# A change to a kernel

A Trainium2 kernel in raw Bass. Each change is traced through the code before it is run; then its result is given, and at the end why.

## The inputs

From the reference program:

~~~python
kernel_name = 'mk_seq_postln_d1_jaxref_r8_83b021'
~~~

The reference program's inputs, by name, type and shape:

~~~text
L0_attn_embeddings: float32 [8, 512, 128]
L0_attn_W_Q: float32 [128, 128]
L0_attn_W_K: float32 [128, 128]
L0_attn_W_V: float32 [128, 128]
L0_ffn_gate_w: float32 [128, 8]
L0_ffn_gate_b: float32 [8]
L0_ffn_w1: float32 [8, 128, 512]
L0_ffn_b1: float32 [8, 512]
L0_ffn_w2: float32 [8, 512, 128]
L0_ffn_b2: float32 [8, 128]
L0_ffn_ln_g: float32 [128]
L0_ffn_ln_b: float32 [128]
~~~

## The kernel

This version passes the check below. Parts that the changes do not touch are left out, as marked.

~~~python
from contextlib import ExitStack
import concourse.bass as bass
from concourse import mybir
F32 = mybir.dt.float32
F16 = mybir.dt.float16
BF16 = mybir.dt.bfloat16
I32 = mybir.dt.int32
U32 = mybir.dt.uint32
U8 = mybir.dt.uint8
ALU = mybir.AluOpType
ACT = mybir.ActivationFunctionType
AX = mybir.AxisListType
P = 128
GROUPS = (4, 4)
UNROLL = 16
LAG = 2
TEMPERATURE = 0.9
EPS = 1e-5
WSCALE = 64.0
MASKED = -1e30
RSQRT_MAGIC = float(0x5F3759DF)
def moe_block(nc, emb, W_Q, W_K, W_V, gate_w, gate_b, w1, b1, w2, b2, ln_g, ln_b, out):
    B, S, D = emb.shape
    E, _, F = w1.shape
    TB = S // P
    NT = B * TB
    N = NT * P
    FC = F // P
    TOPK = 2
    SCALE = float(D) ** -0.5
    assert D == P and TB == 4 and sum(GROUPS) == B and E == 8 and GROUPS[0] == E // 2
    group_tiles, group_first, group_b0 = [], [], []
    for g, nb in enumerate(GROUPS):
# ... lines 34 to 36 left out
    J = sum(group_tiles)
    BODIES = -(-J // UNROLL)
    LAST = J - (BODIES - 1) * UNROLL
    JP = BODIES * UNROLL
    PREFILL = JP // B
    assert JP % B == 0
    SPLIT = group_first[1] // UNROLL
    ROW = D + 2
    GATE, BACK = D, D + 1
    slots = nc.dram_tensor("slots", [JP * P, ROW], F32, kind="Internal").ap()
    returned = nc.dram_tensor("returned", [TOPK * N + JP * P, D], F32, kind="Internal").ap()
    ctx = ExitStack()
    with ctx:
        def sb(name, shape, dt=F32):
            return ctx.enter_context(nc.sbuf_tensor(name, shape, dt))
        def sem(name):
            return ctx.enter_context(nc.semaphore(name))
# ... lines 54 to 56 left out
        mask = sb("mask", [P, P], BF16)
        before = sb("before", [P, P], F16)
        ones_h = sb("ones_h", [P, P], F16)
        ones = sb("ones", [P, 64])
        unused = sb("unused", [P, 1])
        expert_id = sb("expert_id", [P, E])
        wscale = sb("wscale", [P, 1])
        tile_start = sb("tile_start", [1, max(group_tiles)])
        wq, wk, wv = (sb(n, [P, D]) for n in ("wq", "wk", "wv"))
        wqkT = sb("wqkT", [P, 2 * D])
# ... lines 67 to 72 left out
        OFF = [P * i * (i + 1) // 2 for i in range(TB + 1)]
# ... lines 74 to 97 left out
        NG = max(GROUPS) * TB * TOPK
# ... lines 99 to 107 left out
        HB = 4
        passed = sb("passed", [1, max(group_tiles), E])
        passed_n = sb("passed_n", [1, max(group_tiles)])
        expert_of = sb("expert_of", [1, LAG + J + 2], I32)
        rows = sb("rows", [P, TOPK, NT, ROW])
        W = 2 * F
        wf = sb("wf", [P, 2, W])
        PART = 2 * W + P
        experts = sb("experts", [P, E * PART], F16)
        BW, LO = F + D, 32
# ... lines 118 to 127 left out
        SETS = [(t0, t0 + n * TB // 2, g) for g, n in enumerate(GROUPS)
                for t0 in (group_b0[g] * TB, group_b0[g] * TB + n * TB // 2)]
        TA = group_b0[1] * TB
        SUM_FROM = BODIES - 2
        assert TA == UNROLL
        pair = [rows[:, k, :, 0:D] for k in range(TOPK)]
        sum_stats = sb("sum_stats", [P, NT, 6])
        sum_moments = sb("sum_moments", [P, NT, 2])
        sum_var, sum_tmp = sb("sum_var", [P, NT]), sb("sum_tmp", [P, NT])
        sum_rstd, sum_shift = sb("sum_rstd", [P, NT]), sb("sum_shift", [P, NT])
        bank = [ctx.enter_context(nc.psum_tensor(f"bank{i}", [P, 512], F32)) for i in range(8)]
# ... lines 139 to 141 left out
        def prefix_psum(g):
            return (A1, S01)[g][:, 0:2 * TOPK * GROUPS[g] * TB * E]
        const_ready = sem("const_ready")
        ones_ready = sem("ones_ready")
# ... lines 146 to 188 left out
        NCONST, FIRST_CONST = 14, 7
        UNITS = 3
        UNIT = [(0, 1), (2,), (3,)]
        block = ctx.enter_context(nc.Block())
        emb_t = emb.rearrange("b (t p) d -> b p t d", p=P)
        def halves_of(b):
            return rows[:].bitcast(F16)[:, 0, bass.ds(b * TB, TB), :]
        def load_pair(engine, i, t0, t1):
            for k in range(TOPK):
                engine.dma_start(pair[k][:, t0:t1, :],
                                 returned[k * N + t0 * P:k * N + t1 * P, :].rearrange("(t p) d -> p t d", p=P)).then_inc(pair_loaded[i], 16)
        def wf_chunks(k):
            return wf[:, k, :].rearrange("p (c d) -> p c d", d=P)
        def chunks(e, low):
            return experts[:, bass.ds(e * PART, 2 * W)].rearrange("p (c k d) -> p c k d", k=2, d=P)[:, :, low, :]
        @block.sync
        def _(sp):
            def batch(x, b):
                return x[b] if isinstance(b, int) else x[bass.ds(b, 1)].rearrange("a p t d -> (a p) t d")
            def prefill(b):
                sp.dma_start(slots[bass.ds(b * (PREFILL * P), PREFILL * P), :].rearrange("(j p) w -> p j w", p=P),
                             y[:, bass.ds(b * PREFILL, PREFILL), :]).then_inc(prefilled, 16)
            def keep_x1(b):
                sp.wait_ge(xn_ready, b + 1)
                sp.dma_start(x1[:, bass.ds(b * TB, TB), :], xn[:]).then_inc(x1_kept, 16)
            def copy_rows(b, group):
                tiles = bass.ds(b * TB, TB)
                sp.wait_ge(halves_ready, b + 1)
                sp.dma_start(rows[:, 1, tiles, 0:D], rows[:, 0, tiles, 0:D]).then_inc(rows_copied[group], 16)
            def load_x_in(b):
                sp.wait_ge(xT_psum, b)
                sp.dma_start(x_in[:], batch(emb_t, b)).then_inc(x_in_loaded, 16)
            def load_x_res(b):
                sp.wait_ge(attn_read, b)
                sp.dma_start(x_res[:], batch(emb_t, b)).then_inc(x_res_loaded, 16)
            def load_experts(pair):
                for k in range(2):
                    e = 2 * pair + k
                    if not isinstance(e, int) or e >= 2:
                        sp.wait_ge(wl_ready, e - 1)
                    sp.dma_start(wf[:, k, 0:F], w1[bass.ds(e, 1)].rearrange("a p f -> (a p) f")).then_inc(ew_loaded[k], 16)
                    sp.dma_start(wf[:, k, F:W].rearrange("p (c d) -> p c d", c=FC),
                                 w2[bass.ds(e, 1)].rearrange("a (c p) d -> p (a c) d", p=P)).then_inc(ew_loaded[k], 16)
            def beside_step(b, group, experts=False):
                load_x_in(b + 2)
                if experts:
                    load_experts(b)
                keep_x1(b - 1)
                prefill(b)
                load_x_res(b + 1)
                copy_rows(b - 1, group)
# ... lines 240 to 256 left out
            with sp.Fori(1, E // 2) as b:
                beside_step(b, 0, experts=True)
            for b in range(E // 2, GROUPS[0] + 1):
                beside_step(b, 0)
# ... lines 261 to 270 left out
            for g in range(len(GROUPS)):
                sp.wait_ge(dispatched[g], 16 * TOPK * GROUPS[g] * TB)
                i0, i1 = ((0, SPLIT), (SPLIT, BODIES))[g]
                def load_meta(i):
                    sp.dma_start(slot_meta[:, bass.ds(i * UNROLL, UNROLL), :],
                                 slots[bass.ds(i * (UNROLL * P), UNROLL * P), GATE:ROW]
                                 .rearrange("(j p) w -> p j w", p=P)).then_inc(meta_loaded, 16)
                def slot_loads(i, first=False):
                    if not first:
                        sp.wait_ge(meta_loaded, 16 * i)
                        load_meta(i)
                    first_slot = i * (UNROLL * P) if isinstance(i, int) else sp.snap(i * (UNROLL * P))
                    for s in range(UNROLL):
                        if not first:
                            sp.wait_ge(slotT_psum, i * UNROLL + (s - HB + 1))
                            sp.sem_inc(wait_held, 1)
                        elif s >= HB:
                            sp.wait_ge(slotT_psum, s - HB + 1)
                        if isinstance(i, int) and i == SUM_FROM and s == LAG:
                            sp.wait_ge(y_returned[0], 16 * group_tiles[0])
                            for n, (t0, t1, _) in enumerate(SETS[0:2]):
                                load_pair(sp, n, t0, t1)
                        sp.dma_start(slot_x[:, s % HB, :], slots[bass.ds(first_slot + s * P, P), 0:D]).then_inc(slot_loaded[s % HB], 16)
                        if first and s == 1:
                            load_meta(0)
                            copy_rows(B - 1, 1)
                if i0 == 0:
                    slot_loads(0, first=True)
                    i0 = 1
                with sp.Fori(i0, min(i1, SUM_FROM)) as i:
# ... lines 301 to 319 left out
        def _(pe):
            def transpose_x(b):
                pe.wait_ge(x_in_loaded, (b + 1) * 16)
                if not isinstance(b, int) or b:
                    pe.wait_ge(v_ready, b)
                for t in range(TB):
                    m = nc.tensor.transpose(A0[:, t * P:(t + 1) * P], x_in[:, t, :], ident[:])
                m.then_inc(xT_psum, 1)
            def project_g(b):
                pe.wait_ge(xT_ready, b + 1)
                nc.tensor.matmul(A0[:], mqk[:], xT[:], start=True, stop=True).then_inc(g_psum, 1)
            def project_v(b):
                pe.wait_ge(g_ready, b + 1)
                for t in range(TB):
                    m = nc.tensor.matmul(A0[:, t * P:(t + 1) * P], xT[:, t * P:(t + 1) * P], wv[:], start=True, stop=True)
                m.then_inc(v_psum, 1)
            def scores(b):
                pe.wait_ge(g_ready, b + 1)
                if not isinstance(b, int) or b:
                    pe.wait_ge(probs_ready, b * UNITS)
                for u in range(UNITS):
                    for i in UNIT[u]:
                        nc.tensor.matmul(score[i], gT[:, i * P:(i + 1) * P], xT[:, 0:(i + 1) * P], start=True, stop=False)
                        m = nc.tensor.matmul(score[i][:, i * P:(i + 1) * P], ident_b[:], mask[:], start=False, stop=True)
                    m.then_inc(scores_psum, 1)
            def transpose_probs(b, u):
                bk = (T0, T1, T0)[u]
                pe.wait_ge(probs_ready, b * UNITS + (u + 1))
                if u == 2:
                    pe.wait_ge(pT_ready, b * UNITS + 1)
                elif u == 0 and (not isinstance(b, int) or b):
                    pe.wait_ge(pT_ready, b * UNITS)
                o0 = OFF[UNIT[u][0]]
# ... lines 353 to 357 left out
            def weigh_values(b, u):
                pe.wait_ge(pT_ready, b * UNITS + (u + 1))
                if u == 0:
                    pe.wait_ge(v_ready, b + 1)
                    if not isinstance(b, int) or b:
                        pe.wait_ge(attn_read, b)
                for i in UNIT[u]:
# ... lines 365 to 370 left out
            def transpose_xn(b):
                pe.wait_ge(xn_ready, b + 1)
                if not isinstance(b, int) or b:
                    pe.wait_ge(logits_read, b)
                for t in range(TB):
                    m = nc.tensor.transpose(A1[:, t * P:(t + 1) * P], xn[:, t, :], ident[:])
                m.then_inc(xnT_psum, 1)
            def gate(b):
                pe.wait_ge(xnT_ready, b + 1)
                for t in range(TB):
                    m = nc.tensor.matmul(A1[:, t * E:(t + 1) * E], xnT[:, t * P:(t + 1) * P], gw[:], start=True, stop=True)
                m.then_inc(logits_psum, 1)
            def step(b, first=False, last=False, routes=False):
                if not last:
                    transpose_x(b + 1)
                transpose_probs(b, 0)
                transpose_probs(b, 1)
                if not last:
                    project_g(b + 1)
                if routes:
# ... lines 391 to 395 left out
                weigh_values(b, 2)
                if not last:
                    project_v(b + 1)
                if routes:
                    pe.wait_ge(route_read, 1)
                if not first:
                    transpose_xn(b - 1)
                if not last:
                    scores(b + 1)
                if not first:
                    gate(b - 1)
            def prefix_sums(g):
                pe.wait_ge(chosen_ready, group_b0[g] + GROUPS[g])
                t0, n = group_b0[g] * TB, GROUPS[g] * TB
                picked = chosen[:, :, t0:t0 + n, :].rearrange("p k t e -> p k (t e)")
                for k, weights in enumerate((before, ones_h)):
                    where = prefix_psum(g).rearrange("p (i k c) -> p i k c", i=2, k=TOPK)[:, k, :, :]
                    m = nc.tensor.matmul(where, weights[:], picked, start=True, stop=True)
                m.then_inc(route_psum, 1)
            pe.wait_ge(const_ready, FIRST_CONST)
# ... lines 416 to 419 left out
            pe.wait_ge(wT_ready, 1)
            nc.tensor.matmul(A1[:, 2 * P:3 * P], wqkT[:, 0:P], wqkT[:, P:2 * P], start=True, stop=True).then_inc(m_psum, 1)
            pe.wait_ge(m_ready, 1)
            pe.wait_ge(small_loaded, 64)
# ... lines 424 to 426 left out
            ROUTE_AT = group_b0[1] + 1
            step(0, first=True)
            with pe.Fori(1, ROUTE_AT) as b:
                step(b)
            step(ROUTE_AT, routes=True)
            with pe.Fori(ROUTE_AT + 1, B - 1) as b:
                step(b)
            step(B - 1, last=True)
            transpose_xn(B - 1)
            gate(B - 1)
# ... lines 437 to 442 left out
            def transpose_slots(i, s):
                pe.wait_ge(slot_loaded[s % HB], i * (UNROLL // HB * 16) + (s // HB + 1) * 16)
                src = slot_x[:, s % HB, :].bitcast(F16)
                dst = psT[s % 2][:, 0:P].bitcast(F16)
                for k in range(2):
                    m = nc.tensor.transpose(dst[:, k * P:(k + 1) * P], src[:, k * D:(k + 1) * D], ident_h[:])
                m.then_inc(slotT_psum, 1)
            def of_expert(col, n, offset):
                return experts[:].bitcast(U8)[:, 2 * col:][:, bass.ds(offset, 2 * n)].bitcast(F16)
            def expand(i, s, e):
                pe.wait_ge(slotT_ready, i * UNROLL + (s + 1))
                xh, xl = slot_xT[:, s % 2, 0:P], slot_xT[:, s % 2, P:2 * P]
                picked = of_expert(2 * W, P, e)
                for c in range(FC):
                    o = psH[s % 2][:, c * P:(c + 1) * P]
                    high, low = of_expert(2 * c * P, P, e), of_expert((2 * c + 1) * P, P, e)
                    nc.tensor.matmul(o, high, xh, start=True, stop=False)
                    nc.tensor.matmul(o, high, xl, start=False, stop=False)
                    nc.tensor.matmul(o, low, xh, start=False, stop=False)
                    m = nc.tensor.matmul(o, bias[:, c * P:(c + 1) * P], picked, start=False, stop=True)
                m.then_inc(h_psum, 1)
            def contract(j, s, e):
                pe.wait_ge(h_split, j + 1)
                both, main = psY[s % HB][:, 0:2 * D], psY[s % HB][:, 0:D]
                for c in range(FC):
                    col, rows_c = 2 * (F + c * D), slice(c * P, (c + 1) * P)
                    if c == FC - 1:
                        nc.tensor.matmul(main, of_expert(2 * W, P, e), bias[:, F:BW], start=False, stop=False)
                        nc.tensor.matmul(main, hl[:, s % HB, rows_c], of_expert(col, D, e), start=False, stop=False)
                    m = nc.tensor.matmul(both, hh[:, s % HB, rows_c], of_expert(col, 2 * D, e), start=(c == 0), stop=(c == FC - 1))
                    if c < FC - 1:
                        nc.tensor.matmul(main, hl[:, s % HB, rows_c], of_expert(col, D, e), start=False, stop=False)
                m.then_inc(y_psum, 1)
            def expert_numbers(first, n):
                _, e = nc.values_load_multi_w_load_instructions(expert_of[0:1, bass.ds(first, n)],
                                                                engines=[mybir.EngineType.PE], min_val=0, max_val=E - 1,
                                                                skip_runtime_bounds_check_because="assign() computes 0 .. E - 1")
                return [pe.snap(x * (2 * PART)) for x in e]
            def body(i, first=False, last=False):
                e = expert_numbers(i * UNROLL, UNROLL + LAG)
                tiles = LAST if last else UNROLL
                for s in range(tiles):
                    if s < tiles - 1:
                        transpose_slots(i, s + 1)
                    elif not last:
                        transpose_slots(i + 1, 0)
                    if first and s == LAG + 2:
                        pe.wait_ge(attn_read, B)
                    if first and s == LAG + 3:
                        pe.wait_ge(route_read, 2)
                    if not first or s >= LAG:
                        contract(i * UNROLL + s - LAG, (s - LAG) % UNROLL, e[s])
                    expand(i, s, e[s + LAG])
                    if first and s == 0:
                        prefix_sums(1)
            transpose_slots(0, 0)
            body(0, first=True)
            with pe.Fori(1, SPLIT) as i:
                body(i)
            pe.wait_ge(numbers_ready, 2)
            with pe.Fori(SPLIT, BODIES - 1) as i:
                body(i)
            body(BODIES - 1, last=True)
            e = expert_numbers(J, LAG)
            for s in range(LAG):
                contract(J - LAG + s, (J - LAG + s) % UNROLL, e[s])
        @block.scalar
        def _(act):
            def copy_g(b):
                act.wait_ge(g_psum, b + 1)
                nc.scalar.activation(gT[:], A0[:], ACT.Copy).then_inc(g_ready, 1)
            def copy_v(b):
                act.wait_ge(v_psum, b + 1)
                nc.scalar.activation(v[:].rearrange("p t d -> p (t d)"), A0[:], ACT.Copy).then_inc(v_ready, 1)
            def copy_xnT(b):
                act.wait_ge(xnT_psum, b + 1)
                nc.scalar.activation(xnT[:], A1[:], ACT.Copy).then_inc(xnT_ready, 1)
            def copy_probsT(b, u):
                act.wait_ge(pT_psum, b * UNITS + (u + 1))
                a, n = OFF[UNIT[u][0]], OFF[UNIT[u][-1] + 1] - OFF[UNIT[u][0]]
                nc.scalar.activation(probsT[:, a:a + n], (T0, T1, T0)[u][:, 0:n], ACT.Copy).then_inc(pT_ready, 1)
            def normalise_x(b, first=False):
                act.wait_ge(rstd_ready, b + 1)
                if not first:
                    act.wait_ge(x1_kept, b * 16)
                    act.wait_ge(halves_ready, b)
                for t in range(TB):
                    m = nc.scalar.activation(xn[:, t, :], z[:, t, :], ACT.Identity, bias=shift[:, t:t + 1], scale=rstd[:, t:t + 1])
                m.then_inc(xn_ready, 1)
                act.wait_ge(xn_ready, b + 1)
                nc.scalar.activation(halves_of(b)[:, :, 0:D], xn[:], ACT.Copy).then_inc(high_ready, 1)
            def exponentials(b):
                for u in range(UNITS):
                    act.wait_ge(negmax_ready, b * UNITS + (u + 1))
                    for i in UNIT[u]:
                        col = bass.ds(b * TB + i, 1)
                        m = nc.scalar.activation(probs[:, OFF[i]:OFF[i + 1]], score[i], ACT.Exp,
                                                 bias=negmax[:, col], accum_out=rowsum[:, col])
                    m.then_inc(probs_ready, 1)
            def copy_xT(b):
                act.wait_ge(xT_psum, b + 1)
                nc.scalar.activation(xT[:], A0[:], ACT.Copy).then_inc(xT_ready, 1)
            def weights_high(e, k):
                act.wait_ge(ws_ready, e + 1)
                nc.scalar.activation(chunks(e, 0), wf_chunks(k), ACT.Copy).then_inc(wh_ready, 1)
            def step(b, first=False, last=False, pair=None, routes=False):
                if not last:
                    copy_xT(b + 1)
                copy_probsT(b, 0)
                copy_probsT(b, 1)
                if not last:
                    copy_g(b + 1)
                if pair is not None:
                    weights_high(2 * pair, 0)
                    weights_high(2 * pair + 1, 1)
# ... lines 558 to 560 left out
                if not first:
                    normalise_x(b - 1, first=isinstance(b, int) and b == 1)
                if not last:
                    copy_v(b + 1)
                if not first:
                    copy_xnT(b - 1)
                if not last:
                    exponentials(b + 1)
            def gate_exp(g):
                t0, n = group_b0[g] * TB, GROUPS[g] * TB
                act.wait_ge(chosen_ready, group_b0[g] + GROUPS[g])
                nc.scalar.activation(egap[:, t0:t0 + n], gap[:, t0:t0 + n], ACT.Exp,
                                     scale=1.0 / TEMPERATURE).then_inc(egap_ready, 1)
# ... lines 574 to 582 left out
            exponentials(0)
            step(0, first=True)
            ROUTE_AT = group_b0[1] + 1
            step(1, pair=0)
            with act.Fori(2, E // 2 + 1) as b:
                step(b, pair=b - 1)
            step(ROUTE_AT, routes=True)
            with act.Fori(ROUTE_AT + 1, B - 1) as b:
                step(b)
            step(B - 1, last=True)
            normalise_x(B - 1)
            copy_xnT(B - 1)
            def normalise(i, second, first=0, end=TB * 2):
                t0 = SETS[i][0]
                act.wait_ge(moments_ready[i], second + 1)
                for t in range(t0 + first, t0 + end):
                    m = nc.scalar.activation(pair[second][:, t, :], pair[0][:, t, :], ACT.Identity,
                                             bias=sum_shift[:, t:t + 1], scale=sum_rstd[:, t:t + 1])
                m.then_inc(res_ready[i] if second else normed[i], 1)
            def copy_slots(j, s):
                act.wait_ge(slotT_psum, j + 1)
                nc.scalar.activation(slot_xT[:, s % 2, :], psT[s % 2][:, 0:P].bitcast(F16), ACT.Copy).then_inc(slotT_ready, 1)
            def gelu(j, s):
                act.wait_ge(h_psum, j + 1)
                nc.scalar.activation(h[:, s % 2, :], psH[s % 2][:], ACT.Gelu, scale=1.0 / WSCALE).then_inc(gelu_ready, 1)
            def weigh_low(j, s):
                nc.scalar.activation(y_low[:, s % HB, :], psY[s % HB][:, D:2 * D], ACT.Copy,
                                     scale=slot_meta[:, bass.ds(j, 1), 0:1].rearrange("p a d -> p (a d)")).then_inc(y_low_ready, 1)
            def body(i, first=False, last=False):
                act.wait_ge(meta_loaded, (i + 1) * 16)
                tiles = LAST if last else UNROLL
                for s in range(tiles):
                    if s < tiles - 1 or not last:
                        copy_slots(i * UNROLL + (s + 1), s + 1)
                    gelu(i * UNROLL + s, s)
                    if not first or s >= LAG:
                        weigh_low(i * UNROLL + (s - LAG), (s - LAG) % UNROLL)
                    if last and s >= LAST - 2:
                        q = 2 * (s - LAST + 2)
                        normalise(0, 0, q, q + 2)
            copy_slots(0, 0)
            gate_exp(1)
            nc.scalar.activation(unused[:], ones[:, 0:1], ACT.Gelu)
            body(0, first=True)
            with act.Fori(1, BODIES - 1) as i:
                body(i)
            body(BODIES - 1, last=True)
            for s in range(LAG):
                act.wait_ge(y_psum, J - LAG + s + 1)
                weigh_low(J - LAG + s, (J - LAG + s) % UNROLL)
            normalise(0, 0, 4, 6)
            normalise(1, 0)
# ... lines 635 to 639 left out
            normalise(2, 1, 4, 6)
        @block.vector
        def _(dve):
            def maxima(b):
                for u in range(UNITS):
                    dve.wait_ge(scores_psum, b * UNITS + (u + 1))
                    for i in UNIT[u]:
                        m = nc.vector.reduce_max(negmax[:, bass.ds(b * TB + i, 1)], score[i], AX.X, negate=True)
                    m.then_inc(negmax_ready, 1)
            def residual(b):
                dve.wait_ge(attn_psum, b + 1)
                nc.vector.reciprocal(rinv[:], rowsum[:, bass.ds(b * TB, TB)])
                dve.drain()
                dve.wait_ge(x_res_loaded, (b + 1) * 16)
                if not isinstance(b, int) or b:
                    dve.wait_ge(xn_ready, b)
                for t in range(TB):
                    m = nc.vector.scalar_tensor_tensor(out=z[:, t, :], in0=O[:, t * P:(t + 1) * P], scalar=rinv[:, t:t + 1],
                                                       in1=x_res[:, t, :], op0=ALU.mult, op1=ALU.add)
                m.then_inc(attn_read, 1)
            def rsqrt_step(i, r, variance, tmp):
                v = nc.vector
                if i == 0:
                    v.tensor_scalar(r.bitcast(I32), variance.bitcast(I32), -0.5, RSQRT_MAGIC, ALU.mult, ALU.add)
                elif i in (1, 5):
                    v.tensor_tensor(tmp, r, r, ALU.mult)
                elif i == 2:
                    v.tensor_tensor(tmp, tmp, variance, ALU.mult)
                elif i == 3:
                    v.scalar_tensor_tensor(out=tmp, in0=tmp, scalar=-10.0 / 3.0, in1=tmp, op0=ALU.add, op1=ALU.mult)
                elif i == 4:
                    v.scalar_tensor_tensor(out=r, in0=tmp, scalar=5.0, in1=r, op0=ALU.add, op1=ALU.mult)
                elif i == 6:
                    v.scalar_tensor_tensor(out=tmp, in0=tmp, scalar=-0.5 * 0.375 ** 3, in1=variance, op0=ALU.mult, op1=ALU.mult)
                else:
                    v.scalar_tensor_tensor(out=r, in0=tmp, scalar=1.5 * 0.375, in1=r, op0=ALU.add, op1=ALU.mult)
            def norm_and_choose(b, norm=True, choose=True):
                v = nc.vector
                c = b - 1
                ctiles = bass.ds(c * TB, TB)
                if norm:
                    dve.wait_ge(attn_read, b + 1)
                    for t in range(TB):
                        v.bn_stats(stats[:, t, :], z[:, t, :])
                if choose:
                    dve.wait_ge(logits_psum, b)
                    v.tensor_tensor(logits[:], A1[:, 0:TB * E].rearrange("p (t e) -> p t e", t=TB),
                                    gb[:].rearrange("p (a e) -> p a e", a=1).broadcast_to([P, TB, E]), ALU.add).then_inc(logits_read, 1)
                dve.drain()
                if norm:
                    for t in range(TB):
                        v.bn_aggr(moments[:, t, :], stats[:, t, :])
                if choose:
                    for t in range(TB):
                        v.max(top[:, t, :], logits[:, t, :])
                dve.drain()
                if norm:
                    v.tensor_scalar(var[:].rearrange("p (t a) -> p t a", a=1), moments[:, :, 1:2], EPS, None, ALU.add)
                if choose:
                    for t in range(TB):
                        v.max_index(topi[:, t, :], top[:, t, :], logits[:, t, :])
                    v.tensor_tensor(gap[:, ctiles].rearrange("p (t a) -> p t a", a=1), top[:, :, 1:2], top[:, :, 0:1], ALU.subtract)
                dve.drain()
                if norm:
                    rsqrt_step(0, rstd[:], var[:], square[:])
                if choose:
                    for k in range(TOPK):
                        m = v.tensor_tensor(chosen[:, k, ctiles, :],
                                            expert_id[:].rearrange("p (a e) -> p a e", a=1).broadcast_to([P, TB, E]),
                                            topi[:, :, k:k + 1].broadcast_to([P, TB, E]), ALU.is_equal)
                    m.then_inc(chosen_ready, 1)
                if norm:
                    for i in range(1, 8):
                        dve.drain()
                        rsqrt_step(i, rstd[:], var[:], square[:])
                    dve.drain()
                    v.scalar_tensor_tensor(out=shift[:].rearrange("p (t a) -> p t a", a=1), in0=moments[:, :, 0:1], scalar=-1.0,
                                           in1=rstd[:].rearrange("p (t a) -> p t a", a=1), op0=ALU.mult, op1=ALU.mult).then_inc(rstd_ready, 1)
            def low_halves(b):
                dve.wait_ge(high_ready, b + 1)
                x_high, x_low = halves_of(b)[:, :, 0:D], halves_of(b)[:, :, D:2 * D]
                nc.vector.tensor_tensor(x_low, xn[:], x_high, ALU.subtract).then_inc(halves_ready, 1)
            def step(b, first=False, last=False):
                residual(b)
                if not last:
                    maxima(b + 1)
                if not first:
                    low_halves(b - 1)
                norm_and_choose(b, choose=not first)
            def split_biases():
                dve.wait_ge(bias_loaded, 64)
                v, low = nc.vector, slice(LO, LO + E)
                v.tensor_scalar(bias_f[low, :], bias_f[low, :], WSCALE, None, ALU.mult).then_inc(bias_ready, 1)
                v.tensor_scalar(bias[0:E, :], bias_f[0:E, :], WSCALE, None, ALU.mult).then_inc(bias_ready, 1)
                dve.wait_ge(bias_ready, 2)
                v.tensor_copy(bias_t[low, :], bias_f[low, :]).then_inc(bias_ready, 1)
                dve.wait_ge(bias_ready, 3)
                v.tensor_tensor(bias[low, :], bias_f[low, :], bias_t[low, :], ALU.subtract).then_inc(bias_ready, 2)
            ROUTE_LINKS = 14
            def assign_link(g, q):
                v = nc.vector
                t0, n, nt, j0 = group_b0[g] * TB, GROUPS[g] * TB, group_tiles[g], LAG + group_first[g]
                m, w = TOPK * n, TOPK * n * E
                by_row = "p (a e) -> p a e"
                place_, gate_p, q_ = place[:, 0:m, :], p1[:, t0:t0 + n], egap[:, t0:t0 + n]
                if q == 0:
                    dve.wait_ge(route_psum, g + 1)
                    v.tensor_copy(counts[:, 0:2 * w], prefix_psum(g)).then_inc(route_read, 1)
                elif q == 1:
                    total = counts[:, w:2 * w].rearrange("p (m e) -> p m e", e=E)
                    for e in range(E):
                        v.tensor_tensor_scan(running[:, 1:1 + m, e], ones[:, 0:m], total[:, :, e], 0.0, ALU.mult, ALU.add)
                elif q == 2:
                    v.tensor_tensor(place_, counts[:, 0:w].rearrange("p (m e) -> p m e", e=E), running[:, 0:m, :], ALU.add)
                    v.tensor_scalar(padded_i[:], running[:, m, :], float(P - 1), None, ALU.add)
                elif q == 3:
                    v.tensor_scalar(padded_i[:], padded_i[:], -P, None, ALU.bitwise_and)
                elif q == 4:
                    v.tensor_copy(padded[:], padded_i[:])
                elif q == 5:
                    v.tensor_tensor_scan(ends[:], ones[:, 0:E], padded[:], 0.0, ALU.mult, ALU.add)
                elif q == 6:
                    v.tensor_tensor(base[:], ends[:], padded[:], ALU.subtract)
                elif q == 7:
                    v.tensor_tensor(place_, place_, base[:].rearrange(by_row, a=1).broadcast_to([P, m, E]), ALU.add)
                elif q == 8:
                    for k in range(TOPK):
                        place_k = place[:, k * n:(k + 1) * n, :]
                        v.tensor_tensor(place_k, place_k, chosen[:, k, t0:t0 + n, :], ALU.mult)
                    dve.wait_ge(egap_ready, g + 1)
                    v.tensor_scalar(gate_p, q_, WSCALE, WSCALE, ALU.mult, ALU.add)
                elif q == 9:
                    v.reciprocal(gate_p, gate_p)
                    v.tensor_reduce(slot_f[:, 0:m], place_, AX.X, ALU.add)
                elif q == 10:
                    v.tensor_copy(rows[:, 0, t0:t0 + n, GATE], gate_p)
                    v.tensor_tensor(rows[:, 1, t0:t0 + n, GATE], gate_p, q_, ALU.mult)
                    v.tensor_scalar(slot_of[:, g, 0:m], slot_f[:, 0:m], float(group_first[g] * P), None,
                                    ALU.add).then_inc(dispatch_ready, 1)
                elif q == 11:
                    v.tensor_tensor(passed[:, 0:nt, :],
                                    tile_start[:, 0:nt].rearrange("p (t a) -> p t a", a=1).broadcast_to([1, nt, E]),
                                    ends[0:1, :].rearrange(by_row, a=1).broadcast_to([1, nt, E]), ALU.is_ge)
                elif q == 12:
                    v.tensor_reduce(passed_n[:, 0:nt], passed[:, 0:nt, :], AX.X, ALU.add)
                else:
                    v.tensor_scalar(expert_of[:, j0:j0 + nt], passed_n[:, 0:nt], float(E - 1), None, ALU.min).then_inc(numbers_ready, 1)
            nc.vector.memset(running[:, 0, :], 0.0)
            nc.vector.memset(ones[:], 1.0).then_inc(ones_ready, 1)
            dve.wait_ge(ones_ready, 1)
            maxima(0)
            ROUTE_AT = group_b0[1] + 1
            dve.wait_ge(small_loaded, 64)
            dve.wait_ge(const_ready, NCONST)
            split_biases()
            step(0, first=True)
            with dve.Fori(1, ROUTE_AT) as b:
                step(b)
            for q in range(ROUTE_LINKS):
                assign_link(0, q)
                dve.drain()
            with dve.Fori(ROUTE_AT, B - 1) as b:
                step(b)
            step(B - 1, last=True)
            low_halves(B - 1)
            norm_and_choose(B, norm=False)
            assign_link(1, 0)
            dve.drain()
            def split(i, s, sums=(), chain=None, route=None):
                dve.wait_ge(gelu_ready, i * UNROLL + (s + 1))
                nc.vector.tensor_copy(hh[:, s % HB, :], h[:, s % 2, :])
                if chain is not None:
                    moments_link(chain, 0, TA)
                if route is not None:
                    assign_link(1, route)
                dve.drain()
                nc.vector.tensor_tensor(hl[:, s % HB, :], h[:, s % 2, :], hh[:, s % HB, :], ALU.subtract).then_inc(h_split, 1)
                for t in sums:
                    dve.wait_ge(pairs_added, t // 2 + 1)
                    nc.vector.bn_stats(sum_stats[:, t, :], pair[0][:, t, :])
            def weigh(j, s):
                tile = bass.ds(j, 1)
                flat = "p a d -> p (a d)"
                dve.wait_ge(y_low_ready, j + 1)
                nc.vector.scalar_tensor_tensor(out=y[:, tile, 0:D].rearrange(flat), in0=psY[s % HB][:, 0:D],
                                               scalar=slot_meta[:, tile, 0:1].rearrange(flat), in1=y_low[:, s % HB, :],
                                               op0=ALU.mult, op1=ALU.add).then_inc(y_ready, 1)
            def body(i, first=False, last=False, sums=False, chain=None):
                dve.wait_ge(meta_loaded, (i + 1) * 16)
                for s in range(LAST if last else UNROLL):
                    if sums:
                        done = max(s - LAG, 0) + max(s - UNROLL + LAG, 0)
                        tiles = range(done, done + (s >= LAG) + (s >= UNROLL - LAG))
                    else:
                        tiles = ()
                    split(i, s, tiles, None if chain is None or chain + s >= LINKS else chain + s,
                          2 * s + 1 if first and 2 * s + 1 < ROUTE_LINKS else None)
                    if not first or s >= LAG:
                        weigh(i * UNROLL + (s - LAG), (s - LAG) % UNROLL)
                    if first and 2 * s + 2 < ROUTE_LINKS:
                        assign_link(1, 2 * s + 2)
                        dve.drain()
            LINKS = 12
            def moments_link(q, t0, t1):
                rstd_, var_, tmp_ = sum_rstd[:, t0:t1], sum_var[:, t0:t1], sum_tmp[:, t0:t1]
                one = "p (t a) -> p t a"
                if q < 2:
                    half = (t0 + t1) // 2
                    for t in (range(t0, half), range(half, t1))[q]:
                        nc.vector.bn_aggr(sum_moments[:, t, :], sum_stats[:, t, :])
                elif q == 2:
                    nc.vector.tensor_scalar(var_.rearrange(one, a=1), sum_moments[:, t0:t1, 1:2], EPS, None, ALU.add)
                elif q < LINKS - 1:
                    rsqrt_step(q - 3, rstd_, var_, tmp_)
                else:
                    for i, (u0, u1, g) in enumerate(SETS):
                        if t0 <= u0 and u1 <= t1:
                            nc.vector.scalar_tensor_tensor(out=sum_shift[:, u0:u1].rearrange(one, a=1), in0=sum_moments[:, u0:u1, 0:1],
                                                           scalar=-1.0, in1=sum_rstd[:, u0:u1].rearrange(one, a=1),
                                                           op0=ALU.mult, op1=ALU.mult).then_inc(moments_ready[i], 1)
            body(0, first=True)
            with dve.Fori(1, SUM_FROM) as i:
                body(i)
            body(SUM_FROM, sums=True)
            body(BODIES - 1, chain=0, last=True)
            for s in range(LAG):
                weigh(J - LAG + s, (J - LAG + s) % UNROLL)
            def moments_of(t0, t1):
                for t in range(t0, t1):
                    nc.vector.bn_stats(sum_stats[:, t, :], pair[0][:, t, :])
                for q in range(LINKS):
                    if q != 1:
                        dve.drain()
                    moments_link(q, t0, t1)
            def normalise(i, second, first, end):
                t0 = SETS[i][0]
                for t in range(t0 + first, t0 + end):
                    m = nc.vector.tensor_scalar(pair[second][:, t, :], pair[0][:, t, :], sum_moments[:, t, 0:1],
                                                sum_rstd[:, t:t + 1], ALU.subtract, ALU.mult)
                return m
            def times_ln_g(i, first, end):
                t0 = SETS[i][0]
                z_ = pair[0][:, t0 + first:t0 + end, :]
                nc.vector.tensor_tensor(z_, z_, lng[:].rearrange("p (a d) -> p a d", a=1).broadcast_to([P, end - first, D]), ALU.mult)
            def plus_residual(i, first, end):
                t0 = SETS[i][0]
                z_ = pair[0][:, t0 + first:t0 + end, :]
                nc.vector.tensor_tensor(z_, z_, x1[:, t0 + first:t0 + end, :], ALU.add)
            first_, a1, b0, b1 = SETS
            normalise(0, 0, 6, 8)
            dve.drain()
            dve.wait_ge(normed[0], 3)
            dve.wait_ge(x1_ready, 1)
            times_ln_g(0, 0, 8)
            dve.drain()
            plus_residual(0, 0, 8)
            dve.drain()
            moments_of(first_[0], first_[1])
            dve.wait_ge(pair_loaded[2], 16 * TOPK)
            nc.vector.tensor_tensor(pair[0][:, b0[0]:b0[1], :], pair[0][:, b0[0]:b0[1], :], pair[1][:, b0[0]:b0[1], :], ALU.add)
            dve.drain()
            dve.wait_ge(summed[1], 1)
            moments_of(a1[0], b0[1])
            dve.wait_ge(added, 1)
            moments_of(b1[0], b1[1])
            dve.drain()
            normalise(3, 0, 4, 8)
            dve.drain()
            times_ln_g(3, 4, 8)
            dve.wait_ge(normed[3], 1)
            times_ln_g(3, 0, 4)
            dve.drain()
            plus_residual(3, 0, 8)
            dve.drain()
            dve.wait_ge(summed[2], 1)
            moments_of(b0[0], b1[1])
            dve.drain()
            normalise(3, 1, 0, 4).then_inc(res_ready[3], 1)
            normalise(3, 1, 4, 8).then_inc(res_ready[3], 1)
            normalise(2, 1, 6, 8).then_inc(rest_ready, 1)
        @block.gpsimd
        def _(pool):
            made = sem("made")
            g = nc.gpsimd
            g.memset(ident[:], 0.0).then_inc(made, 1)
            g.memset(wscale[:], WSCALE).then_inc(const_ready, 1)
            g.memset(mask[:], 0.0).then_inc(made, 1)
            g.memset(before[:], 1.0).then_inc(made, 1)
            g.memset(ones_h[:], 1.0).then_inc(const_ready, 1)
            pool.wait_ge(made, 3)
            g.affine_select(out=ident[:], in_=ident[:], compare_op=ALU.not_equal, fill=1.0, base=0,
                            pattern=[[-1, P]], channel_multiplier=1).then_inc(const_ready, 1)
            g.affine_select(out=mask[:], in_=mask[:], compare_op=ALU.is_ge, fill=MASKED, base=0,
                            pattern=[[-1, P]], channel_multiplier=1).then_inc(const_ready, 1)
            g.affine_select(out=before[:], in_=before[:], compare_op=ALU.is_gt, fill=0.0, base=0,
                            pattern=[[1, P]], channel_multiplier=-1).then_inc(const_ready, 1)
            pool.wait_ge(const_ready, 5)
            g.tensor_copy(ident_h[:], ident[:]).then_inc(const_ready, 1)
            g.tensor_copy(ident_b[:], ident[:]).then_inc(const_ready, 1)
            g.iota(expert_id[:], [[1, E]], base=0, channel_multiplier=0, allow_small_or_imprecise_dtypes=True).then_inc(const_ready, 1)
            g.iota(tile_start[:], [[P, max(group_tiles)]], base=0, channel_multiplier=0,
                   allow_small_or_imprecise_dtypes=True).then_inc(const_ready, 1)
            g.iota(rows[:, :, :, BACK].bitcast(I32), [[N, TOPK], [P, NT]], base=0, channel_multiplier=1).then_inc(const_ready, 1)
            g.memset(y[:], 0.0).then_inc(made, 1)
            pool.wait_ge(made, 4)
            g.iota(y[:, :, BACK].bitcast(I32), [[P, JP]], base=TOPK * N, channel_multiplier=1).then_inc(const_ready, 1)
            g.memset(expert_of[:], 0).then_inc(const_ready, 1)
            g.memset(bias[:], 0.0).then_inc(const_ready, 1)
            by_expert = experts[:].rearrange("p (e m) -> p e m", e=E)[:, :, 2 * W:PART]
            g.memset(by_expert, 0.0).then_inc(made, 1)
            pool.wait_ge(made, 5)
            g.affine_select(out=by_expert, in_=by_expert, compare_op=ALU.not_equal, fill=1.0, base=0,
                            pattern=[[-1, E], [0, P]], channel_multiplier=1).then_inc(made, 1)
            pool.wait_ge(made, 6)
            g.affine_select(out=by_expert, in_=by_expert, compare_op=ALU.not_equal, fill=1.0, base=-LO,
                            pattern=[[-1, E], [0, P]], channel_multiplier=1).then_inc(const_ready, 1)
            def split_experts(pair):
                for k in range(2):
                    pool.wait_ge(ew_loaded[k], pair * 32 + 32)
                    g.tensor_tensor(wf[:, k, :], wf[:, k, :], wscale[:].broadcast_to([P, W]), ALU.mult).then_inc(ws_ready, 1)
                for k in range(2):
                    e = 2 * pair + k
                    pool.wait_ge(wh_ready, e + 1)
                    g.tensor_tensor(chunks(e, 1), wf_chunks(k), chunks(e, 0), ALU.subtract).then_inc(wl_ready, 1)
            def dispatch(gr, t0, t1):
                n = GROUPS[gr] * TB
                for t in range(t0, t1):
                    for k in range(TOPK):
                        c = k * n + t
                        g.indirect_dma_start(slots, bass.IndirectOffsetOnAxis(ap=slot_of[:, gr, c:c + 1], axis=0),
                                             rows[:, k, group_b0[gr] * TB + t, :], None).then_inc(dispatched[gr], 16)
            with pool.Fori(0, E // 2) as p:
                split_experts(p)
# ... lines 973 to 976 left out
            def give_back(j0, j1, gr):
                for j in range(j0, j1):
                    pool.wait_ge(y_ready, j + 1)
                    g.indirect_dma_start(returned, bass.IndirectOffsetOnAxis(ap=slot_meta[:, j, 1:2].bitcast(U32), axis=0),
                                         y[:, j, 0:D], None).then_inc(y_returned[gr], 16)
            pool.wait_ge(x1_kept, 16 * B)
            for b in range(B):
# ... lines 984 to 986 left out
            EARLY = 2
# ... lines 988 to 992 left out
            give_back(EARLY, group_first[1], 0)
            sums_at = SUM_FROM * UNROLL - 1
            give_back(group_first[1], sums_at, 1)
            for u in range(TA // 2):
# ... lines 997 to 1015 left out
_INS = ["L0_attn_embeddings", "L0_attn_W_Q", "L0_attn_W_K", "L0_attn_W_V", "L0_ffn_gate_w", "L0_ffn_gate_b",
        "L0_ffn_w1", "L0_ffn_b1", "L0_ffn_w2", "L0_ffn_b2", "L0_ffn_ln_g", "L0_ffn_ln_b"]
def kernel(**inputs):
# ... lines 1019 to 1021 left out
    from concourse.bass_utils import run_bass_kernel_spmd as _run
    nc = _bacc.Bacc("TRN2", target_bir_lowering=False, num_devices=1)
    arrays, args = {}, []
    for name in _INS:
        a = _np.ascontiguousarray(inputs[name])
        arrays[f"in_{name}_dram"] = a
        args.append(nc.dram_tensor(f"in_{name}_dram", a.shape, _mybir.dt.from_np(a.dtype), kind="ExternalInput").ap())
    shape = arrays["in_L0_attn_embeddings_dram"].shape
    args.append(nc.dram_tensor("out_0_dram", shape, _mybir.dt.float32, kind="ExternalOutput").ap())
    moe_block(nc, *args)
    r = _run(nc, [arrays], core_ids=[0])
    return r.results[0]["out_0_dram"]
~~~

## The check

Each version is built for the chip and then run in the instruction-level simulator with its race detector on. The run must end, and the outputs must be finite and agree with the reference within bounds. A version can fail by a data race, a semaphore race, a deadlock, NaN or inf, wrong values, a read of memory that it has not written, or a refusal by the build. The simulator fills memory that was never written with NaN and refuses most reads of bytes that still belong to an earlier tile.

## Change 1, to the kernel above

~~~diff
--- before.py
+++ after.py
@@ -805,15 +805,17 @@
             norm_and_choose(B, norm=False)
             assign_link(1, 0)
             dve.drain()
-            def split(i, s, sums=(), chain=None, route=None):
+            def split(i, s, sums=(), before=(), chain=None, route=None):
                 dve.wait_ge(gelu_ready, i * UNROLL + (s + 1))
                 nc.vector.tensor_copy(hh[:, s % HB, :], h[:, s % 2, :])
-                if chain is not None:
+                if chain is not None and chain < LINKS:
                     moments_link(chain, 0, TA)
                 if route is not None:
                     assign_link(1, route)
                 dve.drain()
                 nc.vector.tensor_tensor(hl[:, s % HB, :], h[:, s % 2, :], hh[:, s % HB, :], ALU.subtract).then_inc(h_split, 1)
+                for t in before:
+                    nc.vector.bn_aggr(sum_moments[:, t, :], sum_stats[:, t, :])
                 for t in sums:
                     dve.wait_ge(pairs_added, t // 2 + 1)
                     nc.vector.bn_stats(sum_stats[:, t, :], pair[0][:, t, :])
@@ -824,16 +826,18 @@
                 nc.vector.scalar_tensor_tensor(out=y[:, tile, 0:D].rearrange(flat), in0=psY[s % HB][:, 0:D],
                                                scalar=slot_meta[:, tile, 0:1].rearrange(flat), in1=y_low[:, s % HB, :],
                                                op0=ALU.mult, op1=ALU.add).then_inc(y_ready, 1)
-            def body(i, first=False, last=False, sums=False, chain=None):
+            def tiles_of(s):
+                done = max(s - LAG, 0) + max(s - UNROLL + LAG, 0)
+                return range(done, done + (s >= LAG) + (s >= UNROLL - LAG))
+            def body(i, first=False, last=False, sums=False):
                 dve.wait_ge(meta_loaded, (i + 1) * 16)
                 for s in range(LAST if last else UNROLL):
                     if sums:
-                        done = max(s - LAG, 0) + max(s - UNROLL + LAG, 0)
-                        tiles = range(done, done + (s >= LAG) + (s >= UNROLL - LAG))
+                        split(i, s, tiles_of(s), tiles_of(s - 1))
+                    elif last:
+                        split(i, s, before=tiles_of(UNROLL - 1) if s == 0 else (), chain=s if s > 1 else None)
                     else:
-                        tiles = ()
-                    split(i, s, tiles, None if chain is None or chain + s >= LINKS else chain + s,
-                          2 * s + 1 if first and 2 * s + 1 < ROUTE_LINKS else None)
+                        split(i, s, route=2 * s + 1 if first and 2 * s + 1 < ROUTE_LINKS else None)
                     if not first or s >= LAG:
                         weigh(i * UNROLL + (s - LAG), (s - LAG) % UNROLL)
                     if first and 2 * s + 2 < ROUTE_LINKS:
@@ -861,7 +865,7 @@
             with dve.Fori(1, SUM_FROM) as i:
                 body(i)
             body(SUM_FROM, sums=True)
-            body(BODIES - 1, chain=0, last=True)
+            body(BODIES - 1, last=True)
             for s in range(LAG):
                 weigh(J - LAG + s, (J - LAG + s) % UNROLL)
             def moments_of(t0, t1):
~~~

### Trace

1. The diff in order.
- Hunk 1a: `split` gets a parameter `before=()` between `sums` and `chain`.
- Hunk 1b: the chain guard becomes `chain is not None and chain < LINKS`.
- Hunk 1c: after the `hl` subtract, `split` loops `nc.vector.bn_aggr(sum_moments[:, t, :], sum_stats[:, t, :])` over `before`.
- Hunk 2: `tiles_of(s)` is lifted out of `body`. `body` loses `chain` and has three branches: `sums`, `last` and the rest.
- Hunk 3: the last call drops `chain=0`.
- Buffers touched are `sum_stats` and `sum_moments`, both SBUF. No semaphore, PSUM bank or shape is altered.

2. Names and argument binding. The outer SBUF tensor `before` is shadowed only inside `split`, whose body never uses that tensor. The matmul in `prefix_sums` and the fills in the gpsimd block see the outer name. `split(i, s, tiles_of(s), tiles_of(s - 1))` binds `sums` and then `before`, as the signature orders them. `chain` and `route` are now given by keyword everywhere. Is `LINKS` bound when the guard runs? It is assigned at `LINKS = 12`, before `body(0, first=True)`, the first call. `tiles_of` is defined just above `body`.

3. Values of `tiles_of`, with UNROLL 16 and LAG 2.
- s = -1: done = 0 and both comparisons are false, so the range is empty.
- s = 0 and s = 1 are empty as well.
- s = 2: done 0, giving tile 0. s = 3: tile 1. s = 8: tile 6. s = 13: done 11, tile 11.
- s = 14: done 12, two tiles, 12 and 13.
- s = 15: done = 13 + 1 = 14, tiles 14 and 15.
The union is 0..15, exactly TA = 16 tiles, each once. The old formula gave the same `sums` lists, so the waits `pairs_added >= t // 2 + 1` stand, up to 8 for tile 15.

4. Which tiles get an aggregate? In `body(SUM_FROM, sums=True)`, `before` at s is `tiles_of(s - 1)`. That is nothing for s = 0, 1 and 2, tile 0 at s = 3, tile 7 at s = 10, tile 11 at s = 14, and tiles 12 and 13 at s = 15. In the last body, s = 0 takes `tiles_of(15)`, tiles 14 and 15. Together these are 0..15, each once. Nothing that old links 0 and 1 did is lost.

5. Does each `bn_aggr` read finished statistics? The Trainium skill's VectorE page says the per-op pipeline flush does not make a same-engine read-after-write safe, so something explicit must stand between. Take tile 6. `bn_stats` is issued at the end of `split(3, 8)`. Then `weigh` runs, then `split(3, 9)` issues `tensor_copy` into `hh`, `dve.drain()`, the `hl` subtract, and only then `bn_aggr` of tile 6. The drain lies between write and read. Had the new loop stood before that drain, the newest tile would have been exposed, but it stands after it.

6. The seam between bodies. Tiles 14 and 15 get `bn_stats` in `split(SUM_FROM, 15)`. Next come `weigh`, `dve.wait_ge(meta_loaded, ...)`, and `split(BODIES - 1, 0)` with its `tensor_copy`, `dve.drain()`, `hl` subtract, and aggregates of 14 and 15. The drain in that split closes the read-after-write here too.

7. Could one split mix its own tiles? At s = 15, `before` reads slots 12 and 13 of `sum_stats` while the following `bn_stats` write slots 14 and 15. At s = 14 the read is of 11 and the writes are to 12 and 13. Slots are disjoint six-column slices, so the absence of a drain between the two loops hurts nothing.

8. Does link 2 read finished moments? Link 2 is `tensor_scalar(var_..., sum_moments[:, t0:t1, 1:2], EPS, ...)`. The last body passes `chain=s if s > 1 else None`, so s = 0 and s = 1 run no link and s = 2 runs link 2. The latest moments, 14 and 15, are written after the drain of s = 0. The drain of `split(.., 1)` comes after them and before link 2. This is the tightest spot: with link 2 at s = 1 the link would precede that drain, because `moments_link` is called before `dve.drain()` in the split. The `s > 1` condition keeps it one split later.

9. Later links. s = 3 gives link 3, `rsqrt_step(0)`, and s = 10 gives link 10, `rsqrt_step(7)`. s = 11 gives link 11, which writes `sum_shift` and increments `moments_ready[0]` and `moments_ready[1]`. Between any two stands the drain of a split, as in the old numbering with `chain=0`. For s = 12 and beyond the guard `chain < LINKS` stops the call, so no thirteenth link and no extra increment occurs. `moments_ready` therefore gets its increments in the same slots and counts as before, and ACT's `normalise(0, 0, q, q + 2)`, waiting for `second + 1` = 1, meets an unmoved producer. The lines computing LAST from `group_tiles` are partly left out, but the slot position of link 11 has not moved.

10. Overwrite hazards. Are the moments written too early over a live value? In the printed lines, `sum_moments` is written only by `moments_link`, the new loop and `moments_of`. The latter begins after the last `weigh`, and its readers are DVE links and the DVE `normalise`. ACT reads `sum_rstd` and `sum_shift`, not `sum_moments`. No printed reader of `sum_moments` exists before link 2. The left-out gpsimd lines are not shown and nothing is guessed about them.

11. Routing branch. `body(0, first=True)` takes the else branch: s = 0 gives route 1, s = 6 gives 13, and s = 7 gives 15, which is not < 14, so None. The even links after `weigh` are untouched. In the Fori body the route is None, as before. The register-valued `i` never meets `tiles_of`, since only Python s does.

12. Progress. The added `bn_aggr` ops wait on nothing. They follow the `h_split` increment, so PE's `contract` is released as before. `weigh` for the same s comes slightly later, but still depends only on `y_low_ready`. No new cycle arises. The operands are the same fp32 SBUF slices that old links 0 and 1 used: [P, 6] in, [P, 2] out, one input, so there is no second-input quadrant question.

13. Weighing. Coverage is complete, values are unchanged, and waits and increments keep their counts. The riskiest new access is link 2's read of moments 14 and 15, closed by `dve.drain()` in the s = 1 split. Next is the read of `sum_stats` one split after its write, closed by the drain above the `hl` subtract. The forecast is that the version passes.

Verdict before the run: it passes the check (chance of passing: 96 in 100).

### Result

The version passed the check.

## Why change 1 passed

A near version failed with a data race:

~~~text
RaceCondition: Single-core race (core 0)
READ(sum_moments) without proper synchronization with prior op WRITE(sum_moments) which is DVE instruction #603, but this READ is only synchronized with DVE instructions through #601.
Prior Instruction I-6613 : DVE BNStatsAggregate out=[dt.float32@sum_moments_set+28:[[64, 128], [1, 2]]] in=[dt.float32@sum_stats_set+84:[[192, 128], [1, 6]]] 
[cut]
~~~

From that version to this one:

~~~diff
--- before.py
+++ after.py
@@ -836,5 +836,5 @@
                         split(i, s, tiles_of(s), tiles_of(s - 1))
                     elif last:
-                        split(i, s, before=tiles_of(UNROLL - 1) if s == 0 else (), chain=s + 1 if s else None)
+                        split(i, s, before=tiles_of(UNROLL - 1) if s == 0 else (), chain=s if s > 1 else None)
                     else:
                         split(i, s, route=2 * s + 1 if first and 2 * s + 1 < ROUTE_LINKS else None)
~~~

The easiest place to break is link 2, `tensor_scalar(var_..., sum_moments[:, t0:t1, 1:2], EPS, ...)`, which reads the moments of all 16 tiles. The last two tiles, 14 and 15, are aggregated in the last body at s = 0, after that split's `dve.drain()`. In `split`, `moments_link` is called before the drain of the same split. So link 2 is ordered at s = 2, where the drain of the s = 1 split lies between, and `chain=s if s > 1 else None` puts it there.

The near version had `chain=s + 1 if s else None`, which ran link 2 at s = 1, before any drain followed the aggregates. Its message names the write: `sum_moments_set+28` and `sum_stats_set+84` are tile 14 (14 × 2 and 14 × 6), a DVE `BNStatsAggregate`, #603, while the read was ordered only through #601. The message cuts off the reader; it is likely link 2.

The rule is in the Trainium skill's VectorE page: the per-op flush does not make a same-engine read-after-write safe. The message enforces the same. In this code `dve.drain()` supplies the order. Each tile's `bn_aggr` likewise runs one split after its `bn_stats`, behind the drain above the `hl` subtract.

The trace in hindsight. The forecast was right. Step 8 decided it: it placed link 2 at s = 2, behind the drain of the s = 1 split, and said that link 2 at s = 1 would precede that drain. The near version's race confirms this, with the reader likely link 2. Step 9's slot for link 11 relies on LAST, whose `group_tiles` lines are left out, and step 10 left the unshown gpsimd lines open. The pass settles both for the simulator; how either version behaves on the chip was not run.

To carry over. When aggregation of the last tiles is moved to after a split's drain, check that the first link reading all tiles is issued behind a later drain, since a link called before the drain of its own split gets no order from it.
